# A change to a kernel

A Trainium2 kernel in Tile. Each change is traced through the code before it is run; then its result is given, and at the end why.

## The inputs

From the reference program:

~~~python
kernel_name = 'mk_seq_preln_d1_jaxref_r4_da95c1'
_drawn_inputs = setup_inputs
def setup_inputs(seed: int=0):
    np.random.seed(seed)
    _w = jnp.asarray
    def _L0_attn_setup():
        import jax, jax.numpy as jnp
        import numpy as np
        B, S, D = (4, 512, 256)
        key = jax.random.key(seed)
        k1, k2, k3, k4 = jax.random.split(key, 4)
        x = jax.random.normal(k1, (B, S, D), dtype=jnp.float32)
        Qw = jax.random.normal(k2, (D, D), dtype=jnp.float32) / 40
        Kw = jax.random.normal(k3, (D, D), dtype=jnp.float32) / 40
        Vw = jax.random.normal(k4, (D, D), dtype=jnp.float32) / 40
        return {'x': x, 'Qw': Qw, 'Kw': Kw, 'Vw': Vw}
    _L0_attn_in = _L0_attn_setup()
    def _L0_ffn_setup():
        import jax, jax.numpy as jnp
        import numpy as np
        D_IN, D_H, D_OUT = (256, 256, 256)
        D_MOE = 1024
        N_EXPERTS = 8
        TOP_K = 2
        key = jax.random.key(seed)
        ks = jax.random.split(key, 10)
        s = lambda d: 1.0 / np.sqrt(d)
        x = jax.random.normal(ks[0], (2, 512, D_IN), dtype=jnp.float32)
        W_in = jax.random.normal(ks[1], (D_IN, D_H), dtype=jnp.float32) * s(D_IN)
        b_in = jnp.zeros((D_H,), jnp.float32)
        W_gate = jax.random.normal(ks[2], (D_H, N_EXPERTS), dtype=jnp.float32) * s(D_H)
        b_gate = jnp.zeros((N_EXPERTS,), jnp.float32)
        W1 = jax.random.normal(ks[3], (N_EXPERTS, D_H, D_MOE), dtype=jnp.float32) * s(D_H)
        b1 = jnp.zeros((N_EXPERTS, D_MOE), jnp.float32)
        W2 = jax.random.normal(ks[4], (N_EXPERTS, D_MOE, D_H), dtype=jnp.float32) * s(D_MOE)
        b2 = jnp.zeros((N_EXPERTS, D_H), jnp.float32)
        W_out = jax.random.normal(ks[5], (D_H, D_OUT), dtype=jnp.float32) * s(D_H)
        b_out = jnp.zeros((D_OUT,), jnp.float32)
        return {'x': x, 'W_in': W_in, 'b_in': b_in, 'W_gate': W_gate, 'b_gate': b_gate, 'W1': W1, 'b1': b1, 'W2': W2, 'b2': b2, 'W_out': W_out, 'b_out': b_out}
    _L0_ffn_in = _L0_ffn_setup()
    _d = {'L0_attn_x': _L0_attn_in['x'], 'L0_attn_Qw': _L0_attn_in['Qw'], 'L0_attn_Kw': _L0_attn_in['Kw'], 'L0_attn_Vw': _L0_attn_in['Vw'], 'L0_ffn_W_in': _L0_ffn_in['W_in'], 'L0_ffn_b_in': _L0_ffn_in['b_in'], 'L0_ffn_W_gate': _L0_ffn_in['W_gate'], 'L0_ffn_b_gate': _L0_ffn_in['b_gate'], 'L0_ffn_W1': _L0_ffn_in['W1'], 'L0_ffn_b1': _L0_ffn_in['b1'], 'L0_ffn_W2': _L0_ffn_in['W2'], 'L0_ffn_b2': _L0_ffn_in['b2'], 'L0_ffn_W_out': _L0_ffn_in['W_out'], 'L0_ffn_b_out': _L0_ffn_in['b_out']}
    _x0 = _d['L0_attn_x']
    _d['L0_attn_x'] = jax.random.normal(jax.random.fold_in(jax.random.key(seed), 1), (1, 4096, 256), dtype=_x0.dtype)
    del _x0
    return _d
def setup_inputs(seed=0):
    import zlib
    import numpy as np
    out = dict(_drawn_inputs(seed))
    spreads = {'L0_ffn_b_in': (0.0, 0.1),
     'L0_ffn_b_gate': (0.0, 0.1),
     'L0_ffn_b1': (0.0, 0.1),
     'L0_ffn_b2': (0.0, 0.1),
     'L0_ffn_b_out': (0.0, 0.1)}
    factors = {}
    for name, (base, spread) in spreads.items():
        noise = np.random.default_rng([zlib.crc32(name.encode()), seed]).standard_normal(out[name].shape)
        drawn = base * np.exp(spread * noise) if base else spread * noise
        out[name] = jnp.asarray(drawn.astype(out[name].dtype))
    for name, factor in factors.items():
        out[name] = (out[name] * factor).astype(out[name].dtype)
    return out
~~~

## The kernel

This version passes the check below. Parts that the changes do not touch are left out, as marked.

~~~python
from contextlib import ExitStack
from functools import partial
import concourse.bass as bass
import concourse.tile as tile
from concourse import mybir
from concourse.bass import ds, ts
from concourse.masks import make_identity, make_upper_triangular
from concourse._compat import with_exitstack
F32 = mybir.dt.float32
I32 = mybir.dt.int32
AF = mybir.ActivationFunctionType
ALU = mybir.AluOpType
AX = mybir.AxisListType
SP = mybir.EngineType.SP
P = 128
EPS = 1e-5
MASKED = -1e38
TB = 512
QB = 256
NS = 24
SB = 256
SH = 128
TOPK = 2
SQ = 32
USUAL = 13
BETWEEN = 6
KT = VT = 8
@with_exitstack
def preln_attention_moe_kernel(
    ctx: ExitStack,
    tc: tile.TileContext,
# ... lines 32 to 38 left out
    b_gate: bass.AP,
    W1: bass.AP,
    b1: bass.AP,
    W2: bass.AP,
    b2: bass.AP,
    W_out: bass.AP,
    b_out: bass.AP,
    out: bass.AP,
):
    nc = tc.nc
    _, S, D = x.shape
    NE, _, FF = W1.shape
    NT = S // P
    NB = S // TB
    TPB = TB // P
    ND = D // P
    NF = FF // P
    QSCALE = 1.0 / D**0.5
    R = S + SB
    NBLK = (TOPK * S - NE * (SB - SH)) // SB
    NHALF = (TOPK * S - NE) // SH + NE - NBLK * (SB // SH)
    NONE = TOPK * S
    NFULL = -((NE * (SB - 1) - TOPK * (S - TB)) // SB)
    SU = SB // P
    xs = x.rearrange("o (b t p) d -> (o b) p t d", t=TPB, p=P)
    outs = out.rearrange("o (n p) d -> (o n) p d", p=P)
    const = ctx.enter_context(tc.tile_pool(name="const", bufs=1))
    stream = ctx.enter_context(tc.tile_pool(name="stream", bufs=1))
    dram = ctx.enter_context(tc.tile_pool(name="dram", bufs=1, space=bass.MemoryType.DRAM))
    psum = ctx.enter_context(tc.tile_pool(name="psum", bufs=1, space=bass.MemoryType.PSUM))
    def ps_mm(name):
        return psum.tile([P, TB], F32, tag="mm", name=name, bufs=4)
    def ps_tr(name):
        return psum.tile([P, TB], F32, tag="tr", name=name, bufs=2)
    def ps_o(name):
        return psum.tile([P, TB], F32, tag="o", name=name, bufs=2)
    rows = dram.tile([TOPK * (S + P), D], F32, name="rows")
    slots = dram.tile([NE * R, 1], I32, name="slots")
    bias1 = dram.tile([NE * P, NF], F32, name="bias1")
    parts = dram.tile([TOPK * S, D], F32, name="parts")
    xb = [stream.tile([P, TPB, D], F32, tag=f"x{b}", name=f"x{b}") for b in range(NB)]
    def load_square(w, name, queue=nc.sync):
        t = const.tile([P, ND, w.shape[1]], F32, tag=name, name=name)
        queue.dma_start(out=t, in_=w.rearrange("(c p) e -> p c e", p=P))
        return t
    def load_row(v, name):
        t = const.tile([P, v.shape[0]], F32, tag=name, name=name)
        nc.sync.dma_start(out=t, in_=v.partition_broadcast(P))
        return t
    kw_sb = load_square(Kw, "kw", nc.scalar)
    qw_sb = load_square(Qw, "qw", nc.scalar)
    for j in range(TPB):
        nc.sync.dma_start(out=xb[0][:, j, :], in_=xs[0][:, j, :])
    vw_sb = load_square(Vw, "vw")
    for b in range(1, NB):
        nc.sync.dma_start(out=xb[b], in_=xs[b])
    DG = D + NE
    win_sb = const.tile([P, ND, DG], F32, tag="win", name="win")
    nc.sync.dma_start(out=win_sb[:, :, :D], in_=W_in.rearrange("(c p) e -> p c e", p=P))
    wgate_sb = load_square(W_gate, "wgate")
    wout_sb = load_square(W_out, "wout")
# ... lines 100 to 102 left out
    NBR = NE * NF + ND
    brows = const.tile([NBR, P], F32, tag="brows", name="brows")
    nc.sync.dma_start(out=brows[: NE * NF, :], in_=b1.rearrange("e (f p) -> (e f) p", p=P))
    nc.sync.dma_start(out=brows[NE * NF :, :], in_=b_in.rearrange("(c p) -> c p", p=P))
    ident = const.tile([P, P], F32, tag="ident", name="ident")
    make_identity(nc, ident)
    mask = const.tile([P, P], F32, tag="mask", name="mask")
# ... lines 110 to 119 left out
    ones = const.tile([P, P], F32, tag="ones", name="ones")
    nc.gpsimd.memset(ones, 1.0)
    half = const.tile([P, NT], F32, tag="half", name="half")
    nc.gpsimd.memset(half, -0.5)
    def prepare_biases():
        ptb = ps_tr("pbias")
        nc.tensor.transpose(ptb[:, :NBR], brows, ident[:NBR, :NBR])
        biasT = const.tile([P, NBR], F32, tag="biasT", name="biasT")
        nc.vector.tensor_copy(biasT, ptb[:, :NBR])
        nc.sync.dma_start(
            out=bias1.rearrange("(e p) f -> p e f", p=P),
            in_=biasT[:, : NE * NF].rearrange("p (e f) -> p e f", f=NF),
        )
        winT = piece("winT", ND, D)
        for k in range(ND):
            pt = ps_tr(f"pwin{k}")
            for c in range(ND):
                nc.tensor.transpose(pt[:, ts(c, P)], win_sb[:, c, ts(k, P)], ident)
            nc.vector.tensor_copy(winT[:, k, :], pt[:, :D])
        for c in range(ND):
            pg = ps_o(f"pwg{c}")
            for k in range(ND):
                nc.tensor.matmul(
                    pg[:, :NE],
                    lhsT=winT[:, k, ts(c, P)],
                    rhs=wgate_sb[:, k, :],
                    start=(k == 0),
                    stop=(k == ND - 1),
                )
            nc.vector.tensor_copy(win_sb[:, c, D:], pg[:, :NE])
        binc = piece("binc", ND, P)
        nc.vector.tensor_copy(
            binc, biasT[:, NE * NF :].unsqueeze(2).to_broadcast([P, ND, P])
        )
        pg = ps_o("pbg")
        for k in range(ND):
            nc.tensor.matmul(
                pg[:, :NE],
                lhsT=binc[:, k, :],
# ... lines 159 to 161 left out
            )
        nc.vector.tensor_tensor(bgate_bc, pg[:, :NE], bgate_bc, ALU.add)
    stats = ctx.enter_context(tc.tile_pool(name="stats", bufs=4))
    lns = [
        tuple(
            const.tile([P, NT, w], F32, tag=f"ln{k}{s}", name=f"ln{k}{s}")
# ... lines 168 to 171 left out
    def ln_stats(k, t):
        st = stats.tile([P, 6], F32, tag="bn", name=f"bn{k}_{t}")
        nc.vector.bn_stats(out=st, in_=xb[t // TPB][:, t % TPB, :])
        nc.vector.bn_aggr(out=lns[k][0][:, t, :], in_=st)
    def ln_rstd(k, b):
        s = ts(b, TPB)
        mv, rstd, _ = lns[k]
        nc.gpsimd.tensor_scalar_add(rstd[:, s, 0], mv[:, s, 1], EPS)
        nc.gpsimd.tensor_tensor(rstd[:, s, 0], rstd[:, s, 0], half[:, s], ALU.pow)
    def ln_rows(k, b, pool):
# ... lines 182 to 187 left out
        for j in range(TPB):
            t = b * TPB + j
            z = pool.tile([P, D], F32, tag=f"z{k}", name=f"z{k}_{t}", bufs=TPB)
# ... lines 191 to 195 left out
    def turn(k, b, zs, zT):
        for c in range(ND):
            pt = ps_tr(f"pz{k}_{b}_{c}")
            for j in range(TPB):
                nc.tensor.transpose(pt[:, ts(j, P)], zs[j][:, ts(c, P)], ident)
            nc.vector.tensor_copy(zT[:, c, :], pt)
    share = [const.tile([P, NT], F32, tag=f"share{k}", name=f"share{k}") for k in range(TOPK)]
    seen = const.tile([P, NE], F32, tag="seen0", name="seen0")
    nc.gpsimd.memset(seen, 0.0)
    def enter(b, zs, pool):
        zT = pool.tile([P, ND, TB], F32, tag="z1T", name=f"z1T{b}", bufs=1)
        turn(1, b, zs, zT)
        hr = pool.tile([P, TPB, D], F32, tag="hr", name=f"hr{b}", bufs=1)
        lg = pool.tile([P, TPB, NE], F32, tag="lg", name=f"lg{b}", bufs=2)
        for j in range(TPB):
            ph = ps_mm(f"ph{b}_{j}")
            for c in range(ND):
                nc.tensor.matmul(
                    ph[:, :DG],
                    lhsT=zT[:, c, ts(j, P)],
                    rhs=win_sb[:, c, :],
                    start=(c == 0),
                    stop=(c == ND - 1),
                )
            nc.vector.tensor_tensor(lg[:, j, :], ph[:, D:DG], bgate_bc, ALU.add)
            nc.vector.tensor_tensor(hr[:, j, :], ph[:, :D], bin_bc, ALU.add)
        for k in range(TOPK):
            put = nc.sync.dma_start(
                out=rows[ts(b, TOPK * TB), :].rearrange("(t p k) d -> p t k d", p=P, k=TOPK)[
                    :, :, k, :
                ],
                in_=hr,
            )
            if b == NB - 1:
                tc.add_to_no_dep_group("last", put.ins)
        return lg
    def route(b, lg, seen, pool):
        def small(name, w=1):
            return pool.tile([P, TPB, w], F32, tag=name, name=f"{name}{b}", bufs=2)
        def wide(a):
            return a.to_broadcast([P, TPB, NE])
# ... lines 237 to 258 left out
        now = const.tile([P, NE], F32, tag=f"seen{b + 1}", name=f"seen{b + 1}")
# ... lines 260 to 272 left out
        for k in range(TOPK):
            nc.vector.tensor_tensor(hot[k], hot[k], place, ALU.mult)
            at, ati = small(f"at{k}"), pool.tile(
# ... lines 276 to 301 left out
    attn = ctx.enter_context(tc.tile_pool(name="attn", bufs=1))
    def piece(name, *shape):
        return attn.tile([P, *shape], F32, tag="s", name=name, bufs=NS)
    zT = [attn.tile([P, ND, TB], F32, tag="kt", name=f"zT{b}", bufs=KT) for b in range(NB)]
    vb = [attn.tile([P, TPB, D + 1], F32, tag="v", name=f"v{b}", bufs=VT) for b in range(NB)]
    qk_sb = attn.tile([P, ND, D], F32, tag="qk", name="qk")
    qT = {}
    def prepare_scores():
        wT = {}
        for name, w in (("qwT", qw_sb), ("kwT", kw_sb)):
            wT[name] = attn.tile([P, ND, D], F32, tag=name, name=name)
# ... lines 313 to 329 left out
    def stats0(b):
        for t in range(b * TPB, (b + 1) * TPB):
            ln_stats(0, t)
        ln_rstd(0, b)
    def project(b):
        qT[b] = attn.tile([P, ND, TB], F32, tag="qT", name=f"qT{b}", bufs=2)
# ... lines 336 to 359 left out
    KU = QB // P
    QPB = TB // QB
    def scores(g, between=None):
        b, q = divmod(g, QPB)
        ss, mx = [], None
        top = attn.tile([P, QB], F32, tag="top", name=f"top{g}", bufs=2)
        for c in range(g + 1):
# ... lines 367 to 383 left out
            if c < g:
# ... lines 385 to 387 left out
                else:
                    old = mx
                    mx = attn.tile([P, TB], F32, tag="mx", name=f"mx{g}_{c}", bufs=2)
# ... lines 391 to 404 left out
            for u in range(1, KU):
                nc.vector.tensor_tensor(
                    top[:, u * P :], top[:, u * P :], s[:, u, u * P :], ALU.max
                )
        pt = ps_tr(f"pt{g}")
        for u in range(KU):
            nc.tensor.transpose(pt[:, ts(u, P)], top[:, ts(u, P)], ident)
        m = attn.tile([P, KU], F32, tag="m", name=f"m{g}", bufs=2)
        nc.vector.tensor_reduce(
            m, pt[:, :QB].rearrange("p (u k) -> p u k", k=P), AX.X, ALU.max
        )
        pm = ps_tr(f"pmax{g}")
        for u in range(KU):
            nc.tensor.transpose(pm[:, ts(u, P)], m[:, u : u + 1].to_broadcast([P, P]), ident)
        for c in range(g + 1):
            s = ss[c]
            if c < g:
                nc.vector.tensor_tensor(
                    s, s, pm[:, :QB].unsqueeze(1).to_broadcast([P, KU, QB]), ALU.subtract
                )
                nc.scalar.activation(s, s, AF.Exp)
                continue
            for u in range(KU):
                nc.vector.tensor_tensor(
                    s[:, u, u * P :], s[:, u, u * P :], pm[:, u * P : QB], ALU.subtract
                )
                nc.scalar.activation(s[:, u, u * P :], s[:, u, u * P :], AF.Exp)
        return ss
    def attend(g, ss):
        po = [ps_o(f"po{g}_{u}") for u in range(KU)]
        for c in range(g + 1):
            for k in range(KU):
                kt = c * KU + k
                for u in range(k if c == g else 0, KU):
                    nc.tensor.matmul(
                        po[u][:, : D + 1],
                        lhsT=ss[c][:, k, ts(u, P)],
                        rhs=vb[kt // TPB][:, kt % TPB, :],
                        start=(kt == 0),
                        stop=(kt == g * KU + u),
                    )
        for u in range(KU):
            t = g * KU + u
            rinv = attn.tile([P, 1], F32, tag="rinv", name=f"rinv{t}", bufs=4)
            nc.vector.reciprocal(rinv, po[u][:, D : D + 1])
            xt = xb[t // TPB][:, t % TPB, :]
            nc.vector.scalar_tensor_tensor(
                xt, po[u][:, :D], rinv, xt, ALU.mult, ALU.add
            )
            ln_stats(1, t)
    def plan(k, seen, n, size, spare, taken=None):
        def row8(name, dt=F32):
            return const.tile([P, NE], dt, tag=name + k, name=name + k)
        def table(name, *w, dt=F32):
            return const.tile([P, n, *w], dt, tag=name + k, name=name + k)
        def over_blocks(a):
            return a.unsqueeze(1).to_broadcast([P, n, NE])
        pn = ps_o("pn" + k)
        nc.tensor.matmul(pn[:, :NE], lhsT=ones, rhs=seen, start=True, stop=True)
        count, need = row8("count", I32), row8("need")
        nc.vector.tensor_scalar_add(count, pn[:, :NE], float(spare))
        nc.vector.tensor_single_scalar(
            count, count, size.bit_length() - 1, ALU.arith_shift_right
        )
        nc.vector.tensor_copy(need, count)
        if taken is not None:
            nc.vector.tensor_tensor(need, need, taken, ALU.subtract)
        upto, start = row8("upto"), row8("start")
        nc.vector.tensor_tensor_scan(upto, ones[:, :NE], need, 0.0, ALU.mult, ALU.add)
        nc.vector.tensor_tensor(start, upto, need, ALU.subtract)
        now = row8("now")
        nc.vector.tensor_scalar(now, start, -1.0, float(n), ALU.mult, ALU.add)
        nc.vector.tensor_scalar_max(now, now, 0.0)
        nc.vector.tensor_tensor(now, now, need, ALU.min)
        if taken is not None:
            nc.vector.tensor_tensor(now, now, taken, ALU.add)
            nc.vector.tensor_tensor(start, start, taken, ALU.subtract)
        index = blocks[:, :n].unsqueeze(2)
        grid = table("grid", NE)
        nc.vector.tensor_tensor(
            grid, over_blocks(upto), index.to_broadcast([P, n, NE]), ALU.is_le
        )
        whose, base = table("whose", 1), table("base", 1)
        nc.vector.tensor_reduce(whose, grid, AX.X, ALU.add)
        nc.vector.tensor_scalar_min(whose, whose, float(NE - 1))
        nc.vector.tensor_tensor(
            grid, over_blocks(number), whose.to_broadcast([P, n, NE]), ALU.is_equal
        )
        nc.vector.tensor_tensor(grid, grid, over_blocks(start), ALU.mult)
        nc.vector.tensor_reduce(base, grid, AX.X, ALU.add)
        nc.vector.tensor_tensor(base, index, base, ALU.subtract)
        nc.vector.tensor_scalar(base, base, float(S // size), float(size), ALU.min, ALU.mult)
        nc.vector.scalar_tensor_tensor(base, whose, float(R), base, ALU.mult, ALU.add)
        whose_i, base_i = table("whose_i", dt=I32), table("base_i", dt=I32)
        nc.vector.tensor_copy(whose_i, whose[:, :, 0])
        nc.vector.tensor_copy(base_i, base[:, :, 0])
        total = const.tile([P, 1], I32, tag="total" + k, name="total" + k)
        nc.vector.tensor_copy(total, upto[:, NE - 1 :])
        return whose_i, base_i, now, total
    sure = "whose and base are clamped when they are computed"
    AHEAD = 3
    ALONE = AHEAD + 4
    tables = {}
    work, halves = [], 0
    for n in range(NBLK):
        if n >= ALONE and halves < (n - ALONE + 1) * USUAL // (NBLK - ALONE):
            work.append(("c", halves))
            halves += 1
        work.append(("a", n) if n < NFULL else ("b", n - NFULL))
    more = [("c", m) for m in range(USUAL, NHALF)]
    def fetch_rows(item):
        k, m = item
        su = (SH if k == "c" else SB) // P
        name = f"{k}{m}"
        at = nc.values_load(
            tables[k][1][:1, m : m + 1],
            engines=[SP],
            min_val=0,
            max_val=NE * R - su * P,
            skip_runtime_bounds_check_because=sure,
        )
        slot = const.tile([P, su], I32, tag="slot", name=f"slot_{name}", bufs=10)
        get = nc.sync.dma_start(
            out=slot, in_=slots[ds(at, su * P), :].rearrange("(p u) o -> p (u o)", u=su)
        )
        if k == "a":
            tc.declare_no_dep(get.ins, group="last", reason="full blocks' slots are others")
        h = piece(f"h_{name}", su, D)
        for u in range(su):
            get = nc.gpsimd.indirect_dma_start(
                out=h[:, u, :],
                out_offset=None,
                in_=rows,
                in_offset=bass.IndirectOffsetOnAxis(ap=slot[:, u : u + 1], axis=0),
            )
            if k == "a":
                tc.declare_no_dep(get.ins, group="last", reason="full blocks' rows are others")
        return slot, h
    used = 0
    def fetch_weights(item):
        nonlocal used
        k, m = item
        name, home = f"{k}{m}", used // 2 % 2
        used += 1
        e = nc.values_load(
            tables[k][0][:1, m : m + 1],
            engines=[SP],
            min_val=0,
            max_val=NE - 1,
            skip_runtime_bounds_check_because=sure,
        )
        home, bufs = (("kt", KT), ("v", VT))[home]
        w1, w2 = [], []
        for c in range(ND):
            w1.append(attn.tile([P, FF], F32, tag=home, name=f"w1_{name}_{c}", bufs=bufs))
            nc.sync.dma_start(
                out=w1[c], in_=W1[ds(e, 1), ts(c, P), :].rearrange("o p f -> p (o f)")
            )
        for c in range(2):
            w2.append(
                attn.tile([P, NF // 2, D], F32, tag=home, name=f"w2_{name}_{c}", bufs=bufs)
            )
            nc.sync.dma_start(
                out=w2[c],
                in_=W2[ds(e, 1), ts(c, FF // 2), :].rearrange("o (f p) d -> p (o f) d", p=P),
            )
        c1 = const.tile([P, NF], F32, tag="c1", name=f"c1_{name}", bufs=6)
        nc.sync.dma_start(out=c1, in_=bias1[ds(e * P, P), :])
        c2 = piece(f"c2_{name}", D)
        nc.sync.dma_start(out=c2, in_=b2[ds(e, 1), :].to_broadcast([P, D]))
        return w1, w2, c1, c2
    steady = False
    def pin(done):
        if steady:
            tc.keep_in_program_order(done)
    def squares(to, of):
        for f in range(P // SQ):
            for q in range(P // SQ):
                pin(
                    nc.vector.transpose(
                        to[ts(f, SQ)][..., ts(q, SQ)], of[ts(q, SQ)][..., ts(f, SQ)]
                    )
                )
    def turn_rows(item, h):
        k, m = item
        su = h.shape[1]
        hT = piece(f"hT_{k}{m}", ND, su * P)
        squares(
            hT.rearrange("p c (u s) -> p c u s", u=su),
            h.rearrange("p u (c f) -> p c u f", c=ND),
        )
        return hT
    def hidden(item, got, hT, behind=()):
        k, m = item
        _, _, w1, _, c1, _ = got
        if k == "c":
            for finish in behind:
                finish()
            return hidden_half(f"{k}{m}", w1, c1, hT)
        mid, behind = [], list(behind)
        for f in range(NF):
            if f % 2 == 0:
                mid.append(piece(f"mid_{k}{m}_{f}", 2, SB))
            pm = ps_mm(f"pm_{k}{m}_{f}")
            for c in range(ND):
                pin(
                    nc.tensor.matmul(
                        pm[:, :SB],
                        lhsT=w1[c][:, ts(f, P)],
                        rhs=hT[:, c, :],
                        start=(c == 0),
                        stop=(c == ND - 1),
                    )
                )
            pin(
                nc.scalar.activation(
                    mid[f // 2][:, f % 2, :], pm[:, :SB], AF.Relu, bias=c1[:, f : f + 1]
                )
            )
            if f > 2:
                for finish in behind[:2]:
                    finish()
                behind = behind[2:]
        return [mid[f // 2][:, f % 2, :] for f in range(NF)], ()
    def hidden_half(name, w1, c1, hT):
        raw = attn.tile([P, FF], F32, tag="z1T", name=f"raw_{name}", bufs=1)
        for i in range(FF // TB):
            pm = ps_mm(f"pm_{name}_{i}")
            for c in range(ND):
                pin(
                    nc.tensor.matmul(
                        pm,
                        lhsT=hT[:, c, :],
                        rhs=w1[c][:, ts(i, TB)],
                        start=(c == 0),
                        stop=(c == ND - 1),
                    )
                )
            pin(nc.scalar.copy(raw[:, ts(i, TB)], pm))
        mid = attn.tile([P, NF, P], F32, tag="qT", name=f"mid_{name}", bufs=2)
        squares(mid, raw.rearrange("p (b f) -> p b f", f=P))
        def finish(f):
            pin(
                nc.scalar.activation(
                    mid[:, f, :], mid[:, f, :], AF.Relu, bias=c1[:, f : f + 1]
                )
            )
        return [mid[:, f, :] for f in range(NF)], [partial(finish, f) for f in range(NF)]
    def contribute(item, got, mid):
        k, m = item
        slot, h, _, w2, _, c2 = got
        su = h.shape[1]
        y = piece(f"y_{k}{m}", su, D)
        for u in range(su):
            name = f"pe_{k}{m}_{u}"
            pe = ps_o(name) if u else ps_tr(name)
            for f in range(NF):
                pin(
                    nc.tensor.matmul(
                        pe[:, :D],
                        lhsT=mid[f][:, ts(u, P)],
                        rhs=w2[f // (NF // 2)][:, f % (NF // 2), :],
                        start=(f == 0),
                        stop=(f == NF - 1),
                    )
                )
            pin(nc.vector.tensor_tensor(y[:, u, :], pe[:, :D], c2, ALU.add))
            put = nc.gpsimd.indirect_dma_start(
                out=parts,
                out_offset=bass.IndirectOffsetOnAxis(ap=slot[:, u : u + 1], axis=0),
                in_=y[:, u, :],
                in_offset=None,
                bounds_check=NONE - 1,
                oob_is_err=False,
            )
            tc.declare_no_dep(put.ins, group="parts", reason="assignments are distinct")
            tc.add_to_no_dep_group("parts", put.ins)
    stats0(0)
    ready = prepare_scores()
    first_rows = ln_rows(0, 0, attn)
    with tc.issue_after(ready.ins):
        turn(0, 0, first_rows, zT[0])
    ready = project(0)
    with tc.issue_after(ready.ins):
        stats0(1)
    before = const.tile([P, P], F32, tag="before", name="before")
    make_upper_triangular(nc, before, 1.0, diag=False)
    rank = const.tile([P, TPB, NE], F32, tag="rank", name="rank")
    first = const.tile([P, TPB, NE], F32, tag="first", name="first")
    number = const.tile([P, NE], F32, tag="number", name="number")
    for e in range(NE):
        nc.gpsimd.memset(rank[:, :, e : e + 1], float(NE - e))
        nc.gpsimd.memset(first[:, :, e : e + 1], float(e * R))
        nc.gpsimd.memset(number[:, e : e + 1], float(e))
    blocks = const.tile([P, NFULL], F32, tag="blocks", name="blocks")
    nc.gpsimd.iota(
        blocks, [[1, NFULL]], base=0, channel_multiplier=0, allow_small_or_imprecise_dtypes=True
    )
    assign = const.tile([P, NT, TOPK], I32, tag="assign", name="assign")
    nc.gpsimd.iota(assign, [[TOPK * P, NT], [1, TOPK]], base=0, channel_multiplier=TOPK)
    empty = attn.tile([P, NE * R // P], I32, tag="s", name="empty", bufs=NS)
    nc.gpsimd.memset(empty, NONE)
    nc.sync.dma_start(out=slots.rearrange("(p n) o -> p (n o)", p=P), in_=empty)
    zero = piece("zero", D)
    nc.gpsimd.memset(zero, 0.0)
    nc.sync.dma_start(
        out=rows[TOPK * (S - TB) :, :].rearrange("(t p) d -> p t d", p=P),
        in_=zero.unsqueeze(1).to_broadcast([P, TOPK * (TPB + 1), D]),
    )
    prepare_biases()
    row = scores(0)
    for g in range(NT // KU):
        b, q = divmod(g, QPB)
        coming = q == 0 and b + 1 < NB
        lg = []
        def send():
            lg.append(enter(b - 1, rows1, attn))
        last = q == 0 and b == NB - 1
        nxt = None
        if g + 1 < NT // KU:
            nxt = scores(g + 1, send if last else None)
        if coming:
            ahead = ln_rows(0, b + 1, attn)
        if last:
            seen = route(b - 1, lg[0], seen, attn)
            tables["a"] = plan("a", seen, NFULL, SB, 0)
            got, hTs = {}, {}
            for n in range(AHEAD + 1):
                got[n] = fetch_rows(work[n])
            for n in range(AHEAD):
                got[n] += fetch_weights(work[n])
        elif q == 0 and b > 0:
            send()
        if coming:
            turn(0, b + 1, ahead, zT[b + 1])
        attend(g, row)
        row = nxt
        if coming:
            project(b + 1)
        if lg and not last:
            seen = route(b - 1, lg[0], seen, attn)
        if q == QPB - 1:
            ln_rstd(1, b)
            if b + 2 < NB:
                stats0(b + 2)
            rows1 = ln_rows(1, b, attn)
    for n in range(AHEAD):
        hTs[n] = turn_rows(work[n], got[n][1])
    mid, behind = hidden(work[0], got[0], hTs.pop(0))
    for n, item in enumerate(work):
        steady = n >= AHEAD
        if n + AHEAD + 1 < len(work):
            got[n + AHEAD + 1] = fetch_rows(work[n + AHEAD + 1])
        if n + AHEAD < len(work):
            got[n + AHEAD] += fetch_weights(work[n + AHEAD])
        following = None
        if n + 1 < len(work):
            following, behind = hidden(work[n + 1], got[n + 1], hTs.pop(n + 1), behind)
        if n == 0:
            lg = enter(NB - 1, rows1, attn)
        if n == 1:
            seen = route(NB - 1, lg, seen, attn)
            tables["b"] = plan("b", seen, NBLK - NFULL, SB, SB - SH - 1, tables["a"][2])
            taken = const.tile([P, NE], F32, tag="halves", name="halves")
            nc.vector.tensor_scalar_mul(taken, tables["b"][2], float(SB // SH))
            tables["c"] = plan("c", seen, NHALF, SH, SH - 1, taken)
            halves_left = nc.values_load(
                tables["c"][3][:1, :1],
                min_val=0,
                max_val=NHALF,
                skip_runtime_bounds_check_because="the sum of the experts' half blocks",
            )
        contribute(item, got.pop(n), mid)
        if n + AHEAD < len(work):
            hTs[n + AHEAD] = turn_rows(work[n + AHEAD], got[n + AHEAD][1])
        mid = following
    steady = False
    with tc.If(halves_left > USUAL):
        for item in more:
            one = fetch_rows(item) + fetch_weights(item)
            mid, behind = hidden(item, one, turn_rows(item, one[1]))
            for finish in behind:
                finish()
            contribute(item, one, mid)
    HT = TPB // 2
    yps = {}
    for b in range(NB):
        for i in range(2):
            home, bufs = (("kt", KT), ("v", VT))[i]
            yp = attn.tile([P, HT, TOPK, D], F32, tag=home, name=f"yp{b}_{i}", bufs=bufs)
            part = parts[ds((b * TPB + i * HT) * P * TOPK, HT * P * TOPK), :].rearrange(
                "(t p k) d -> p t k d", p=P, k=TOPK
            )
            step = 1 if b == 0 else HT
            for j in range(0, HT, step):
                nc.sync.dma_start(out=yp[:, j : j + step], in_=part[:, j : j + step])
            yps[b, i] = yp
    def gather(b):
        pts = [ps_tr(f"pa{b}_{c}") for c in range(ND)]
        for i in range(2):
            acc = piece(f"acc{b}_{i}", HT, D)
            yp = yps[b, i]
            for j in range(HT):
                t = b * TPB + i * HT + j
                nc.scalar.mul(acc[:, j, :], yp[:, j, 0, :], share[0][:, t : t + 1])
                nc.vector.scalar_tensor_tensor(
# ... lines 811 to 814 left out
                    ALU.mult,
                    ALU.add,
                )
                for c in range(ND):
                    nc.tensor.transpose(
                        pts[c][:, ts(i * HT + j, P)], acc[:, j, ts(c, P)], ident
                    )
        aT = [piece(f"aT{b}_{c}", TB) for c in range(ND)]
        for c in range(ND):
            nc.scalar.copy(aT[c], pts[c])
        return aT
    def leave(b, aT):
        for i in range(2):
            ot = piece(f"ot{b}_{i}", HT, D)
            for j in range(HT):
                pf = ps_mm(f"pf{b}_{i}_{j}")
                for c in range(ND):
                    nc.tensor.matmul(
                        pf[:, :D],
                        lhsT=aT[c][:, ts(i * HT + j, P)],
                        rhs=wout_sb[:, c, :],
                        start=(c == 0),
                        stop=(c == ND - 1),
                    )
                t = i * HT + j
                nc.vector.tensor_tensor(ot[:, j, :], pf[:, :D], xb[b][:, t, :], ALU.add)
                if b == NB - 1:
                    nc.sync.dma_start(out=outs[b * TPB + t], in_=ot[:, j, :])
            if b < NB - 1:
                t = b * TPB + i * HT
                nc.sync.dma_start(out=outs[t : t + HT].rearrange("t p d -> p t d"), in_=ot)
    aT = gather(0)
    for b in range(NB):
        following = gather(b + 1) if b + 1 < NB else None
        leave(b, aT)
        aT = following
_INS = [
# ... lines 852 to 855 left out
_OUTS = [((1, 4096, 256), "float32")]
def kernel(**inputs):
# ... lines 858 to 864 left out
    for name in _INS:
        a = _np.ascontiguousarray(inputs[name])
        arrays[f"in_{name}_dram"] = a
        args.append(nc.dram_tensor(f"in_{name}_dram", a.shape, _mybir.dt.from_np(a.dtype), kind="ExternalInput").ap())
    for i, (shape, dtype) in enumerate(_OUTS):
        dt = _mybir.dt.from_np(_np.dtype(dtype))
        args.append(nc.dram_tensor(f"out_{i}_dram", shape, dt, kind="ExternalOutput").ap())
    with _tile.TileContext(nc) as tc:
        preln_attention_moe_kernel(tc, *args)
    r = _run(nc, [arrays], core_ids=[0])
    got = tuple(r.results[0][f"out_{i}_dram"] for i in range(len(_OUTS)))
    return got[0]
~~~

## The check

Each version is built for the chip and then run in the instruction-level simulator with its race detector on. The run must end, and the outputs must be finite and agree with the reference within bounds. A version can fail by a data race, a semaphore race, a deadlock, NaN or inf, wrong values, a read of memory that it has not written, or a refusal by the build. The simulator fills memory that was never written with NaN and refuses most reads of bytes that still belong to an earlier tile. Tile gives a tile its slot at its first write; tiles of one tag take their slots in the order in which the code first writes them, while other ready work may be reordered; a deadlock over slots is found when the kernel is built. The race detector takes semaphore waits and drains, with what follows from them, as order. Queue order serves between TensorE's matmuls and transposes, except in the row-tile case below; on another engine it does not order a compute instruction's write after an earlier compute instruction's read, whatever the distance. It also counts as data races, when nothing orders them, two engines on one PSUM bank and 32-partition quadrant, reads included; two matmuls from different row tiles of one tiling mode into one bank and quadrant; and two Pool instructions in which different Q7 cores both read or both write the same 16 partitions, the cores being counted from each operand's start partition. A wait on an engine's compute instruction covers its earlier compute instructions. Most reads of SBUF or PSUM bytes last written under another tensor's name are refused, padding included.

## Change 1, to the kernel above

~~~diff
--- before.py
+++ after.py
@@ -20,9 +20,10 @@
 NS = 24
 SB = 256
 SH = 128
+SQR = 64
 TOPK = 2
 SQ = 32
-USUAL = 13
+USUAL = 6
 BETWEEN = 6
 KT = VT = 8
 @with_exitstack
@@ -55,8 +56,9 @@
     NF = FF // P
     QSCALE = 1.0 / D**0.5
     R = S + SB
-    NBLK = (TOPK * S - NE * (SB - SH)) // SB
-    NHALF = (TOPK * S - NE) // SH + NE - NBLK * (SB // SH)
+    NBLK = (TOPK * S - NE * (SB - SQR)) // SB
+    NHALF = (TOPK * S - NE * (SH - SQR)) // SH - NBLK * (SB // SH)
+    NPAIR = ((TOPK * S - NE) // SQR + NE - (NBLK * SB + NHALF * SH) // SQR + 1) // 2
     NONE = TOPK * S
     NFULL = -((NE * (SB - 1) - TOPK * (S - TB)) // SB)
     SU = SB // P
@@ -505,30 +507,42 @@
     AHEAD = 3
     ALONE = AHEAD + 4
     tables = {}
-    work, halves = [], 0
-    for n in range(NBLK):
-        if n >= ALONE and halves < (n - ALONE + 1) * USUAL // (NBLK - ALONE):
-            work.append(("c", halves))
-            halves += 1
-        work.append(("a", n) if n < NFULL else ("b", n - NFULL))
-    more = [("c", m) for m in range(USUAL, NHALF)]
+    blocks_work = [("a", n) for n in range(NFULL)] + [("b", n) for n in range(NBLK - NFULL)]
+    halves_work = [("c", m) for m in range(NHALF)]
+    work, blocks_work = blocks_work[:ALONE], blocks_work[ALONE:]
+    for m in range(USUAL):
+        work.append(("d", m))
+        for k in range((NBLK - ALONE) * (m + 1) // USUAL - (NBLK - ALONE) * m // USUAL):
+            work.append(blocks_work.pop(0))
+            if k < NHALF * (m + 1) // USUAL - NHALF * m // USUAL:
+                work.append(halves_work.pop(0))
+    more = [("d", m) for m in range(USUAL, NPAIR)]
+    HOMES = (KT + VT) // 4
+    def sets_of(item):
+        return 2 if item[0] == "d" else 1
     def fetch_rows(item):
         k, m = item
-        su = (SH if k == "c" else SB) // P
+        su = (SB if k in "ab" else SH) // P
         name = f"{k}{m}"
-        at = nc.values_load(
-            tables[k][1][:1, m : m + 1],
-            engines=[SP],
-            min_val=0,
-            max_val=NE * R - su * P,
-            skip_runtime_bounds_check_because=sure,
-        )
         slot = const.tile([P, su], I32, tag="slot", name=f"slot_{name}", bufs=10)
-        get = nc.sync.dma_start(
-            out=slot, in_=slots[ds(at, su * P), :].rearrange("(p u) o -> p (u o)", u=su)
-        )
-        if k == "a":
-            tc.declare_no_dep(get.ins, group="last", reason="full blocks' slots are others")
+        parties = sets_of(item)
+        rest = P // parties
+        for j in range(parties):
+            at = nc.values_load(
+                tables[k][1][:1, parties * m + j : parties * m + j + 1],
+                engines=[SP],
+                min_val=0,
+                max_val=NE * R - su * rest,
+                skip_runtime_bounds_check_because=sure,
+            )
+            get = nc.sync.dma_start(
+                out=slot[ts(j, rest), :],
+                in_=slots[ds(at, su * rest), :].rearrange("(p u) o -> p (u o)", u=su),
+            )
+            if k == "a":
+                tc.declare_no_dep(
+                    get.ins, group="last", reason="full blocks' slots are others"
+                )
         h = piece(f"h_{name}", su, D)
         for u in range(su):
             get = nc.gpsimd.indirect_dma_start(
@@ -544,35 +558,47 @@
     def fetch_weights(item):
         nonlocal used
         k, m = item
-        name, home = f"{k}{m}", used // 2 % 2
-        used += 1
-        e = nc.values_load(
-            tables[k][0][:1, m : m + 1],
-            engines=[SP],
-            min_val=0,
-            max_val=NE - 1,
-            skip_runtime_bounds_check_because=sure,
-        )
-        home, bufs = (("kt", KT), ("v", VT))[home]
-        w1, w2 = [], []
-        for c in range(ND):
-            w1.append(attn.tile([P, FF], F32, tag=home, name=f"w1_{name}_{c}", bufs=bufs))
+        parties = sets_of(item)
+        sets, c2 = [], attn.tile([P, D], F32, tag="z0", name=f"c2_{k}{m}", bufs=TPB)
+        es = [
+            nc.values_load(
+                tables[k][0][:1, parties * m + j : parties * m + j + 1],
+                engines=[SP],
+                min_val=0,
+                max_val=NE - 1,
+                skip_runtime_bounds_check_because=sure,
+            )
+            for j in range(parties)
+        ]
+        homes = [(("kt", KT), ("v", VT))[(used + j) // 2 % 2] for j in range(parties)]
+        used += parties
+        for j, (e, (home, bufs)) in enumerate(zip(es, homes)):
+            w1 = [
+                attn.tile([P, FF], F32, tag=home, name=f"w1_{k}{m}_{j}_{c}", bufs=bufs)
+                for c in range(ND)
+            ]
+            for c in range(ND):
+                nc.sync.dma_start(
+                    out=w1[c], in_=W1[ds(e, 1), ts(c, P), :].rearrange("o p f -> p (o f)")
+                )
+            c1 = const.tile([P, NF], F32, tag="c1", name=f"c1_{k}{m}_{j}", bufs=7)
+            nc.sync.dma_start(out=c1, in_=bias1[ds(e * P, P), :])
+            sets.append((w1, [], c1))
+        for j, (e, (home, bufs)) in enumerate(zip(es, homes)):
+            for c in range(2):
+                w2 = attn.tile(
+                    [P, NF // 2, D], F32, tag=home, name=f"w2_{k}{m}_{j}_{c}", bufs=bufs
+                )
+                nc.sync.dma_start(
+                    out=w2,
+                    in_=W2[ds(e, 1), ts(c, FF // 2), :].rearrange("o (f p) d -> p (o f) d", p=P),
+                )
+                sets[j][1].append(w2)
+            rest = P // parties
             nc.sync.dma_start(
-                out=w1[c], in_=W1[ds(e, 1), ts(c, P), :].rearrange("o p f -> p (o f)")
-            )
-        for c in range(2):
-            w2.append(
-                attn.tile([P, NF // 2, D], F32, tag=home, name=f"w2_{name}_{c}", bufs=bufs)
-            )
-            nc.sync.dma_start(
-                out=w2[c],
-                in_=W2[ds(e, 1), ts(c, FF // 2), :].rearrange("o (f p) d -> p (o f) d", p=P),
-            )
-        c1 = const.tile([P, NF], F32, tag="c1", name=f"c1_{name}", bufs=6)
-        nc.sync.dma_start(out=c1, in_=bias1[ds(e * P, P), :])
-        c2 = piece(f"c2_{name}", D)
-        nc.sync.dma_start(out=c2, in_=b2[ds(e, 1), :].to_broadcast([P, D]))
-        return w1, w2, c1, c2
+                out=c2[ts(j, rest), :], in_=b2[ds(e, 1), :].to_broadcast([rest, D])
+            )
+        return sets, c2
     steady = False
     def pin(done):
         if steady:
@@ -596,11 +622,12 @@
         return hT
     def hidden(item, got, hT, behind=()):
         k, m = item
-        _, _, w1, _, c1, _ = got
-        if k == "c":
+        _, _, sets, _ = got
+        if k in "cd":
             for finish in behind:
                 finish()
-            return hidden_half(f"{k}{m}", w1, c1, hT)
+            return hidden_half(f"{k}{m}", sets, hT)
+        w1, _, c1 = sets[0]
         mid, behind = [], list(behind)
         for f in range(NF):
             if f % 2 == 0:
@@ -626,48 +653,55 @@
                     finish()
                 behind = behind[2:]
         return [mid[f // 2][:, f % 2, :] for f in range(NF)], ()
-    def hidden_half(name, w1, c1, hT):
+    def hidden_half(name, sets, hT):
+        rest = P // len(sets)
         raw = attn.tile([P, FF], F32, tag="z1T", name=f"raw_{name}", bufs=1)
         for i in range(FF // TB):
             pm = ps_mm(f"pm_{name}_{i}")
             for c in range(ND):
-                pin(
-                    nc.tensor.matmul(
-                        pm,
-                        lhsT=hT[:, c, :],
-                        rhs=w1[c][:, ts(i, TB)],
-                        start=(c == 0),
-                        stop=(c == ND - 1),
+                for j, (w1, _, _) in enumerate(sets):
+                    pin(
+                        nc.tensor.matmul(
+                            pm[ts(j, rest), :],
+                            lhsT=hT[:, c, ts(j, rest)],
+                            rhs=w1[c][:, ts(i, TB)],
+                            start=(c == 0),
+                            stop=(c == ND - 1),
+                        )
                     )
-                )
             pin(nc.scalar.copy(raw[:, ts(i, TB)], pm))
         mid = attn.tile([P, NF, P], F32, tag="qT", name=f"mid_{name}", bufs=2)
         squares(mid, raw.rearrange("p (b f) -> p b f", f=P))
+        for j, (_, _, c1) in enumerate(sets[1:], 1):
+            for f in range(NF):
+                on = mid[:, f, ts(j, rest)]
+                pin(
+                    nc.vector.tensor_scalar(on, on, c1[:, f : f + 1], 0.0, ALU.add, ALU.max)
+                )
         def finish(f):
-            pin(
-                nc.scalar.activation(
-                    mid[:, f, :], mid[:, f, :], AF.Relu, bias=c1[:, f : f + 1]
-                )
-            )
+            on = mid[:, f, :rest]
+            pin(nc.scalar.activation(on, on, AF.Relu, bias=sets[0][2][:, f : f + 1]))
         return [mid[:, f, :] for f in range(NF)], [partial(finish, f) for f in range(NF)]
     def contribute(item, got, mid):
         k, m = item
-        slot, h, _, w2, _, c2 = got
+        slot, h, sets, c2 = got
         su = h.shape[1]
+        rest = P // len(sets)
         y = piece(f"y_{k}{m}", su, D)
         for u in range(su):
             name = f"pe_{k}{m}_{u}"
             pe = ps_o(name) if u else ps_tr(name)
             for f in range(NF):
-                pin(
-                    nc.tensor.matmul(
-                        pe[:, :D],
-                        lhsT=mid[f][:, ts(u, P)],
-                        rhs=w2[f // (NF // 2)][:, f % (NF // 2), :],
-                        start=(f == 0),
-                        stop=(f == NF - 1),
+                for j, (_, w2, _) in enumerate(sets):
+                    pin(
+                        nc.tensor.matmul(
+                            pe[ts(j, rest), :D],
+                            lhsT=mid[f][:, ts(u, P)][:, ts(j, rest)],
+                            rhs=w2[f // (NF // 2)][:, f % (NF // 2), :],
+                            start=(f == 0),
+                            stop=(f == NF - 1),
+                        )
                     )
-                )
             pin(nc.vector.tensor_tensor(y[:, u, :], pe[:, :D], c2, ALU.add))
             put = nc.gpsimd.indirect_dma_start(
                 out=parts,
@@ -733,6 +767,7 @@
                 got[n] = fetch_rows(work[n])
             for n in range(AHEAD):
                 got[n] += fetch_weights(work[n])
+            weighed = AHEAD
         elif q == 0 and b > 0:
             send()
         if coming:
@@ -755,8 +790,9 @@
         steady = n >= AHEAD
         if n + AHEAD + 1 < len(work):
             got[n + AHEAD + 1] = fetch_rows(work[n + AHEAD + 1])
-        if n + AHEAD < len(work):
-            got[n + AHEAD] += fetch_weights(work[n + AHEAD])
+        while weighed < len(work) and sum(map(sets_of, work[n : weighed + 1])) <= HOMES:
+            got[weighed] += fetch_weights(work[weighed])
+            weighed += 1
         following = None
         if n + 1 < len(work):
             following, behind = hidden(work[n + 1], got[n + 1], hTs.pop(n + 1), behind)
@@ -764,22 +800,25 @@
             lg = enter(NB - 1, rows1, attn)
         if n == 1:
             seen = route(NB - 1, lg, seen, attn)
-            tables["b"] = plan("b", seen, NBLK - NFULL, SB, SB - SH - 1, tables["a"][2])
-            taken = const.tile([P, NE], F32, tag="halves", name="halves")
-            nc.vector.tensor_scalar_mul(taken, tables["b"][2], float(SB // SH))
-            tables["c"] = plan("c", seen, NHALF, SH, SH - 1, taken)
-            halves_left = nc.values_load(
-                tables["c"][3][:1, :1],
+            tables["b"] = plan("b", seen, NBLK - NFULL, SB, SQR - 1, tables["a"][2])
+            def twice(k):
+                taken = const.tile([P, NE], F32, tag="twice" + k, name="twice" + k)
+                nc.vector.tensor_scalar_mul(taken, tables[k][2], 2.0)
+                return taken
+            tables["c"] = plan("c", seen, NHALF, SH, SQR - 1, twice("b"))
+            tables["d"] = plan("d", seen, 2 * NPAIR, SQR, SQR - 1, twice("c"))
+            quarters_left = nc.values_load(
+                tables["d"][3][:1, :1],
                 min_val=0,
-                max_val=NHALF,
-                skip_runtime_bounds_check_because="the sum of the experts' half blocks",
+                max_val=2 * NPAIR,
+                skip_runtime_bounds_check_because="the sum of the experts' quarters",
             )
         contribute(item, got.pop(n), mid)
         if n + AHEAD < len(work):
             hTs[n + AHEAD] = turn_rows(work[n + AHEAD], got[n + AHEAD][1])
         mid = following
     steady = False
-    with tc.If(halves_left > USUAL):
+    with tc.If(quarters_left > 2 * USUAL):
         for item in more:
             one = fetch_rows(item) + fetch_weights(item)
             mid, behind = hidden(item, one, turn_rows(item, one[1]))
~~~

### Trace

1. The hunks in order.
- Constants: `SQR = 64`, `USUAL = 6`.
- Counts: new `NBLK`, `NHALF`, `NPAIR`.
- Work list: a/b blocks, c halves, d pairs; `HOMES = 4`; `fetch_rows` fills `slot` in `parties` partition ranges.
- `fetch_weights`: a d item takes two weight sets from tags "kt"/"v"; `c2` moves to tag "z0" (bufs 4); "c1" gets bufs 7.
- `hidden`: unpacks `sets`.
- `hidden_half`, `contribute`: matmuls into `pm[ts(j, rest)]` and `pe[ts(j, rest), :D]`; a VectorE bias and relu on columns 64:128 of `mid`.
- `weighed = AHEAD`.
- Main loop: weight fetches limited by `HOMES`.
- Plans b, c, d, `twice`, `quarters_left`, the `If` condition.

2. Counts. S=4096, NE=8, R=4352. NBLK=(8192−1536)//256=26. NHALF=(8192−512)//128−52=8. NPAIR=(127+8−(6656+1024)//64+1)//2=16//2=8. NFULL: 2040−7168=−5128, floor division by 256 gives −21, so 21. Plan sizes are 21, 5, 8, 16, all within `blocks` of width 21. `more` is d6, d7, which read table columns up to 15 of 16.

3. Work list. Seven a blocks come first, and 19 remain. Block counts per m: 3,3,3,3,3,4. Half counts: 1,1,2,1,1,2, each no larger than the block count, total 8. The list: a0–a6, d0(7), a7, c0(9), a8, a9, d1(12), a10, c1, a11, a12, d2(17), and so on, 40 items. No two d items are nearer than five positions. Do the tables exist when traced? At n=1 `fetch_rows` takes work[5], an a item; d0's rows are fetched at n=3, after the plans traced at n=1.

4. Coverage. Sum of ceil(count/64) lies between 128 and 135. Plan b wants floor((count+63)/256) blocks per expert; the remainder is at most 192, so the total is at least 26 and exactly 26 are granted, 21 of them by plan a. Plan c wants floor((count+63)/128); the remainder is at most 64, so at least 60 halves in total, less 52 taken, is at least 8. Plan d then has at most 135−120=15 quarters and at least 8, within 16. Padding entries: `whose` clamps to 7, `base` continues past expert 7's count into slots holding `NONE`, clamped to 4096 + 64 ≤ R. Those gather the zeroed rows 8192.. and the scatter drops them by `bounds_check=NONE - 1`. Each assignment is scattered once, so the "parts" no-dependency claim holds.

5. Weight fetch timing. n=0: work[0:4] sums to 4, so item 3 is fetched. n=3: item 6 is fetched; work[3:8]=6 stops. n=4: work[4:8]=5, nothing. n=5: work[5:8]=4, d0 is fetched, needed at n=6. n=6: work[6:9]=4, a7. n=7: work[7:10]=4, c0. n=8: items 10 and 11. Any three consecutive items sum to at most 4, so `got[n + 1]` always has weights before `hidden`.

6. Slots in "kt" and "v". Set s lives in home s//2%2, four tiles each, eight slots a home. The live window spans at most four consecutive sets, which always hold two of each home: 4,5,6,7 or 5,6,7,8 alike. d0 takes sets 7 ("v") and 8 ("kt"); at n=5 sets 5 and 6 are live, so each home has eight tiles. Set 8's tiles replace set 4's, freed by `hidden` at n=3 and `contribute` at n=4. d1 takes sets 13 ("kt") and 14 ("v"). When both sets share a home, the order w1,w1,w1,w1,w2.. differs, but all eight earlier tiles belong to items already contributed or inside the window count. In the `If`, d6 and d7 run one after another with two sets each. No cycle forms here.

7. Does `c2` in "z0" block? Four slots, at most four items weighed and unconsumed. The z0 row tiles come from `ln_rows(0, ...)`, same shape [P, D] and bufs TPB, pool `attn`. The last `ln_rows(0, 7)` is traced at g=12 (b=6, q=0) and turned in the same trip; the first `c2` tiles are traced at g=14. After that no z0 row tile is made. At n=0 `c2` of items 0–3 fill four slots; item 4's waits for `contribute` of item 0, which needs nothing issued later on the sync queue except what the earlier weight waits already impose. The lines between in `ln_rows` are left out. For d items two DMAs write partitions 0:64 and 64:128, so `c2` is whole before the add. "c1" holds at most four live tiles of seven.

8. `slot` for a d item: su=1, two DMAs of 64 entries into partitions 0:64 and 64:128, whole before the gather. The rearrange with u=1 gives [64,1]. `max_val` is NE*R−64.

9. Split matmuls. `pm[0:64]` takes `lhsT=hT[:, c, 0:64]`, `pm[64:128]` takes columns 64:128; K is 128 for both, so they are column tiles at 0 and 64 of one row tile. Does the second `start=True` clear the first group's bits? The Trainium skill, "PSUM — Partial Sum Buffer", states that the first flag clears the bank only on the quadrants written, and that groups in different quadrants are independent. j=0 writes quadrants 0–1, j=1 quadrants 2–3. Order c0j0 (start), c0j1 (start), c1j0, c1j1 accumulates correctly. The same page allows different column tiles into one bank; the race rule concerns row tiles only. The copy reads all 128 partitions and 512 columns, all written. `pe` follows the same pattern over f=0..7, with `[:, :D]` written on both halves.

10. Values. Token p of `h` becomes column p of `hT`, partition p of `raw`, column p of `mid[:, f]`. Columns 0:64 get ScalarE relu with set 0's `c1`; columns 64:128 get add then max 0 with set 1's `c1`, a float32 [128,1] SBUF scalar starting at partition 0, legal for VectorE. The two engines write disjoint columns, each after the `squares` transposes by a tracked dependency. `finish` closures run in the next `hidden`: for an a/b item at f=3..6, two each; for c/d at once. The last item is b4, whose `behind` is empty. `contribute` of the d item follows in the same trip.

11. Pinned order: the new `tensor_scalar` ops sit on VectorE after `squares` and before the `y` add; they wait on `c1`, fetched a trip earlier. Trace order is a valid order for the data, so pinning adds no cycle unless a tile waits for a slot that only work traced later frees; for the weight slots that rests on the window of step 6.

12. Space. New const tiles are small: plan d tables about a dozen tiles, one more "c1" slot, `twice`. Plan c shrinks from 15 to 8 columns. No large tag grows, and "s" loses its `c2` tiles.

13. Weighing. No certain fault was found. The riskiest new access is the interleaved pair of accumulation groups in one bank, closed by `pm[ts(j, rest), :]` placing them on separate quadrants. Next is the exact fill of "kt", "v" and "z0", closed by the `<= HOMES` test; a scheduler reorder or SBUF margin remains possible. The forecast is a pass.

Verdict before the run: it passes the check (chance of passing: 77 in 100).

### Result

The version passed the check. It also gave the right result on a Trainium2 chip.

## Why change 1 passed

A near version deadlocked:

~~~text
DeadlockException: Deadlock detected!
Tile w2_d1_1_0_7182 (needed by I-7183, InstDMACopy from kernel.py::579) is waiting for a slot of tag 'v' of pool 'attn' (bufs=8); all of that tag's slots are held by w1_d1_0_0_7164, w1_d1_0_1_7166, w1_d1_1_0_7178, w1_d1_1_1_7180, w2_d0_0_0_6944, w2_d0_0_1_6946, w2_d1_0_0_7168, w2_d1_0_1_7170.
Tile pm_a19_4_7320 (needed by I-7321, InstMatmult from kernel.py::627) is waiting for a slot of tag 'mm' of pool 'psum' (bufs=4); all of that tag's slots are held by pm_a19_0_7300, pm_a19_1_7304, pm_a19_2_7309, pm_a19_3_7313.
If the tiles on a line above must be live at the same time, raise bufs= for their tag or give some of them another tag.
[cut]
~~~

From that version to this one (the hunks that bear on the fault; 3 others are left out):

~~~diff
--- before.py
+++ after.py
@@ -508,12 +508,17 @@
     ALONE = AHEAD + 4
     tables = {}
-    small = [("c", m) for m in range(NHALF)] + [("d", m) for m in range(USUAL)]
-    work, done = [], 0
-    for n in range(NBLK):
-        if n >= ALONE and done < (n - ALONE + 1) * len(small) // (NBLK - ALONE):
-            work.append(small[done])
-            done += 1
-        work.append(("a", n) if n < NFULL else ("b", n - NFULL))
+    blocks_work = [("a", n) for n in range(NFULL)] + [("b", n) for n in range(NBLK - NFULL)]
+    halves_work = [("c", m) for m in range(NHALF)]
+    work, blocks_work = blocks_work[:ALONE], blocks_work[ALONE:]
+    for m in range(USUAL):
+        work.append(("d", m))
+        for k in range((NBLK - ALONE) * (m + 1) // USUAL - (NBLK - ALONE) * m // USUAL):
+            work.append(blocks_work.pop(0))
+            if k < NHALF * (m + 1) // USUAL - NHALF * m // USUAL:
+                work.append(halves_work.pop(0))
     more = [("d", m) for m in range(USUAL, NPAIR)]
+    HOMES = (KT + VT) // 4
+    def sets_of(item):
+        return 2 if item[0] == "d" else 1
     def fetch_rows(item):
         k, m = item
@@ -757,4 +768,5 @@
             for n in range(AHEAD):
                 got[n] += fetch_weights(work[n])
+            weighed = AHEAD
         elif q == 0 and b > 0:
             send()
@@ -779,6 +791,7 @@
         if n + AHEAD + 1 < len(work):
             got[n + AHEAD + 1] = fetch_rows(work[n + AHEAD + 1])
-        if n + AHEAD < len(work):
-            got[n + AHEAD] += fetch_weights(work[n + AHEAD])
+        while weighed < len(work) and sum(map(sets_of, work[n : weighed + 1])) <= HOMES:
+            got[weighed] += fetch_weights(work[weighed])
+            weighed += 1
         following = None
         if n + 1 < len(work):
~~~

The tightest place is the weight slots. A weight set is four tiles, and `KT = VT = 8` gives room for four sets. A "d" item takes two. The line `sum(map(sets_of, work[n : weighed + 1])) <= HOMES` keeps the fetched, unfinished sets at four or fewer, and `(used + j) // 2 % 2` puts two of any four consecutive sets in each tag. This rule is a count from the code.

The near version fetched `work[n + AHEAD]` on every trip, and its list ran a18, d0, a19, d1. After 19 blocks and 8 halves, d0 takes sets 27 ("v") and 28 ("kt"), a19 takes 29 ("kt"), and d1 takes 30 and 31, both "v". Fetching d1 on a18's trip spans six sets. The message lists the eight holders of "v": two `w2_d0_0`, four tiles of d1's set 0 and two `w1_d1_1`. So `w2_d1_1_0` waits.

The `w2_d0_0` tiles free only after `contribute` of d0, which is pinned behind `hidden` of a19, and that stalls at `pm_a19_4`. The message is cut before the closing link. It is likely work queued behind the blocked load.

In the original kernel the same fixed fetch was safe because every item took one set, so four items were four sets. The `HOMES` test with the old list is not run.

The trace in hindsight. Steps 5 and 6 decided it: the window of four sets, two per tag, is what the near version broke. Step 13 ranked the split PSUM groups above the slot fill, but the near version failed on slots. The pass settles the SBUF margin and the reorder doubt for this build, and the correct chip result supports step 9. Step 7 rested partly on left-out lines of `ln_rows`, and step 12 formed no space total.

To carry over. When one work item starts to take two weight sets from tags with fixed `bufs`, count the prefetch window in sets rather than items. Follow the real work list to see which tag each set lands in and which later step frees it.
